# A change to a kernel

A Trainium2 kernel in raw Bass. Each change is traced through the code before it is run; then its result is given, and at the end why.

## The inputs

From the reference program:

~~~python
kernel_name = 'mk_flamingo_gated_d4_seqx_r8_942a25'
~~~

The reference program's inputs, by name, type and shape:

~~~text
x: float32 [32, 128, 128]
ctx_1024: float32 [32, 128, 128]
mask_BxSxS2_if1: int32 [32, 128, 128]
mask_1x1xSxS2_bf1: bool [1, 1, 128, 128]
g_xattn: float32 [4]
g_ffn: float32 [4]
L0_xattn_w_q: float32 [128, 128]
L0_xattn_w_k: float32 [128, 128]
L0_xattn_w_v: float32 [128, 128]
L0_xattn_w_o: float32 [128, 128]
L0_xattn_b_o: float32 [128]
L0_ffn_gate_w: float32 [8, 128]
L0_ffn_gate_bias: float32 [8]
L0_ffn_w1: float32 [8, 128, 128]
L0_ffn_w3: float32 [8, 128, 128]
L0_ffn_w2: float32 [8, 128, 128]
L0_ffn_sw1: float32 [256, 128]
L0_ffn_sw3: float32 [256, 128]
L0_ffn_sw2: float32 [128, 256]
L1_xattn_Wq: float32 [128, 128]
L1_xattn_bq: float32 [128]
L1_xattn_Wk: float32 [128, 128]
L1_xattn_bk: float32 [128]
L1_xattn_Wv: float32 [128, 128]
L1_xattn_bv: float32 [128]
L1_xattn_Wo: float32 [128, 128]
L1_xattn_bo: float32 [128]
L1_ffn_Wq: float32 [16, 64, 128]
L1_ffn_Wk: float32 [16, 64, 128]
L1_ffn_Wv: float32 [8, 64, 128]
L1_ffn_Ws: float32 [16, 8, 128]
L1_ffn_Wd: float32 [16, 8, 128]
L1_ffn_Wo: float32 [8, 128, 64]
L2_xattn_ig_kernel: float32 [384, 4]
L2_xattn_ig_bias: float32 [4]
L2_xattn_fg_kernel: float32 [384, 4]
L2_xattn_fg_bias: float32 [4]
L2_xattn_outnorm_weight: float32 [4, 32]
L2_ffn_w1: float32 [512, 128]
L2_ffn_conv_w: float32 [512, 1, 3]
L2_ffn_conv_b: float32 [512]
L2_ffn_w2: float32 [128, 512]
L3_xattn_Wq: float32 [128, 128]
L3_xattn_bq: float32 [128]
L3_xattn_Wk: float32 [128, 128]
L3_xattn_bk: float32 [128]
L3_xattn_Wv: float32 [128, 128]
L3_xattn_bv: float32 [128]
L3_xattn_Wo: float32 [128, 128]
L3_xattn_bo: float32 [128]
L3_xattn_W1: float32 [128, 512]
L3_xattn_b1: float32 [512]
L3_xattn_W2: float32 [512, 128]
L3_xattn_b2: float32 [128]
L3_xattn_ln1_g: float32 [128]
L3_xattn_ln1_b: float32 [128]
L3_xattn_ln2_g: float32 [128]
L3_xattn_ln2_b: float32 [128]
L3_ffn_gate_w: float32 [16, 128]
L3_ffn_bias_e: float32 [16]
L3_ffn_up_w: float32 [16, 64, 128]
L3_ffn_down_w: float32 [16, 128, 64]
L3_ffn_shared_up: float32 [256, 128]
L3_ffn_shared_down: float32 [128, 256]
~~~

## The kernel

This version passes the check below. Parts that the changes do not touch are left out, as marked.

~~~python
from contextlib import ExitStack
import numpy as np
import concourse.bass as bass
from concourse import mybir
F32 = mybir.dt.float32
BF16 = mybir.dt.bfloat16
I32 = mybir.dt.int32
U8 = mybir.dt.uint8
ALU = mybir.AluOpType
ACT = mybir.ActivationFunctionType
AX = mybir.AxisListType
B, S, D = 32, 128, 128
G = 2
LANES = 2
TURNS = B // (G * LANES)
T = G * S
H, DH = 16, 8
HQ = 4
NEG = -1.0e30
LN_EPS = 1e-5
E0, F0 = 8, 2
E1, D1 = 8, 64
NH2, DH2 = 4, 32
F2 = 512
# ... lines 25 to 36 left out
def weave(*lanes):
    heads = [[next(g), n, g] for n, g in enumerate(lanes)]
    while heads:
        head = min(heads, key=lambda h: (h[0], h[1]))
        beat = next(head[2], None)
# ... lines 42 to 50 left out
    def n(self, i, j=0):
        return i * self.per + j + 1
class Ticks:
# ... lines 54 to 57 left out
    def up(self, k):
        self.n[k] += 1
# ... lines 60 to 66 stand in the diff
        wq1=128, bq1=1, wk1=128, bk1=1, wv1=128, wo1=128,
        sq1=H * D1, sk1=H * D1, sv1=E1 * D1, sg1=2 * H * E1, so1=E1 * D1 // 128 * 128,
        gk2=3 * 2 * NH2, gb2=2 * NH2, nw2=128, cw1=F2, conv=3 * F2, cw2=F2,
# ... lines 70 to 73 left out
    at, cols = 0, {}
    for name, n in sizes.items():
        cols[name] = (at, n)
        at += n
    return cols, at
COLS, NCOLS = weight_columns()
BIAS_ROWS = dict(bo0=(0, 0), bv1=(0, 128), bo1=(0, 256), bv3=(0, 384), bo3=(32, 0), fb2_3=(32, 128), convb=(64, 0))
def b3(ap, n=G):
    return ap.rearrange("p (b c) -> p b c", b=n)
def bc(ap, axis, n):
    a = ap.unsqueeze(axis)
    shape = list(a.shape)
    shape[axis] = n
    return a.broadcast_to(shape)
def cols(n, width=128):
    return slice(n * width, (n + 1) * width)
def build(nc, x_in, ctx_in, ctxT_in, mask0_in, mask1_in, w_in, pick_in, out):
    with ExitStack() as ctx:
        def sb(name, cols, dt=F32, parts=128):
            return ctx.enter_context(nc.sbuf_tensor(name, [parts, cols], dt))
        def pair(name, cols, dt=F32):
            return [sb(f"{name}_{k}", cols, dt) for k in range(LANES)]
        def sem(name):
            return ctx.enter_context(nc.semaphore(name))
        def signal(name, per):
            return Signal([sem(f"{name}_{k}") for k in range(LANES)], per)
        s_w1, s_w2 = sem("w1_loaded"), sem("w2_loaded")
        s_setup, s_gates, s_rows = sem("setup"), sem("gates"), sem("rows")
        s_wsum, s_wtot, s_quant = sem("wsum"), sem("wtot"), sem("quant")
        ctx_ld, x_ld, out_st = signal("ctx_ld", 48), signal("x_ld", 16), signal("out_st", 16)
        x_up = signal("x_up", 8)
# ... lines 105 to 114 stand in the diff
        ac_ps, th_ok, h_ok = signal("ac_ps", 20), signal("th_ok", 10), signal("h_ok", 20)
        gp_ok, gT_ps, gT_ok = signal("gp_ok", 2), signal("gT_ps", 2), signal("gT_ok", 2)
        wd_ps, hw_ok = signal("wd_ps", 16), signal("hw_ok", 16)
        g1_ps, g1_ok, t1_ok = signal("g1_ps", 1), signal("g1_ok", 1), signal("t1_ok", 1)
        tile_ps, tile_ok = signal("tile_ps", 22), signal("tile_ok", 22)
        mv_ok, rc_ok, oa_ok, m4_ok = signal("mv_ok", 4), signal("rc_ok", 8), signal("oa_ok", 8), signal("m4_ok", 8)
        u_ok, uT_ps, uT_ok = signal("u_ok", 2), signal("uT_ps", 2), signal("uT_ok", 2)
        g2_ps, sp_ok, lf_ok, cu_ps = (signal(n, 1) for n in ("g2_ps", "sp_ok", "lf_ok", "cu_ps"))
        dg_ok, a_ps, an_ok, d_ok = (signal(n, 4) for n in ("dg_ok", "a_ps", "an_ok", "d_ok"))
        c_ps, c_ok, cT_ps, cT_ok = (signal(n, 4) for n in ("c_ps", "c_ok", "cT_ps", "cT_ok"))
# ... lines 125 to 131 stand in the diff
            return wt[:, start + a:start + (n if b is None else b)]
        m1_ld = sb("m1_ld", 128, U8)
        identb, ones, causb = sb("identb", 128, BF16), sb("ones", 128), sb("causb", 128, BF16)
        mb1 = sb("mb1", 128, BF16)
        onesb, rowsb = sb("onesb", 128, BF16), sb("rowsb", 512, BF16, 67)
        tg = sb("tg", 8)
        half = sb("half", 8)
        bq1s = sb("bq1s", 2)
        wstat = sb("wstat", 8)
        wconv = w("conv")
        w2b = w("cw1", 0, F2 // 2).bitcast(BF16)
        ident = w("ident")
        pick0b = sb("pick0b", E0, BF16)
        pick3b = sb("pick3b", E3 // 2 * 128, BF16, 3 * E3)
        qk = pair("qk", 2 * 8 * T)
# ... lines 147 to 149 left out
        m_ld, mb0 = pair("m_ld", T, I32), pair("mb0", T, BF16)
        x, ctxN, ctxT, xn, xnT = (pair(n, T) for n in ("x", "ctxN", "ctxT", "xn", "xnT"))
        va, oa = pair("va", G * H * (D1 + 1)), pair("oa", G * H * D1)
        pv1 = pair("pv1", G * E1 * D1)
        U = pair("U", E1 * D1)
        gs, gm, gt = (pair(n, G * 256) for n in ("gs", "gm", "gt"))
        prod = pair("prod", 2 * 1024)
        P, PT = pair("P", 2 * 512), pair("PT", 2 * 512)
        nm = pair("nm", 16)
# ... lines 159 to 165 stand in the diff
        gw1, gw2 = [o[:, 0:512] for o in oa], [o[:, 512:1024] for o in oa]
        r2 = [v[:, 0:G * F2 // 2].bitcast(BF16) for v in va]
# ... lines 168 to 174 stand in the diff
            return pe.matmul(acc, onesb[row:row + 3, :], rowsb[row:row + 3, col:col + n], start=False, stop=True)
        def pe_turn(pe, k, i, j, src, n):
# ... lines 177 to 180 left out
        def pe_small_attention(pe, k, i, s):
# ... lines 182 to 189 left out
            pe.matmul(bank(k, 0)[:, 0:T], wk, ctxT[k][:, :], start=True, stop=True).then_inc(k_ps[k], 1)
# ... lines 191 to 195 left out
            e.then_inc(v_ps[k], 1)
            yield t0 + 0.1 * span
            pe_turn(pe, k, i, (XN_A0, XN_A1)[s], xn[k], 2)
# ... lines 199 to 246 stand in the diff
                e = pe.transpose(bank(k, 0)[:, cols(b)], oa[k][:, cols(b)], ident)
            e.then_inc(oT_ps[k], 1)
            yield t0 + 0.95 * span
            pe.wait_ge(oT_ok[k], oT_ok.n(i, s))
            for b in range(G):
                o = bank(k, 1)[:, cols(b)]
# ... lines 253 to 258 stand in the diff
            pe_turn(pe, k, i, XN_M0, xn[k], 0)
            yield t0 + 0.1 * span
# ... lines 261 to 264 left out
            for n in range(E0 + F0):
# ... lines 266 to 270 left out
                first = 2 if n % 2 == 0 else 0
# ... lines 272 to 303 left out
        def pe_switched_attention(pe, k, i):
            t0, span = begins(k, i, SW), SPAN[SW]
            qA, kA = qk[k][:, 0:8 * T], qk[k][:, 8 * T:16 * T]
            v4 = va[k][:, :].rearrange("p (b h d) -> p b h d", b=G, h=H)
# ... lines 308 to 318 left out
            for n in range(16):
# ... lines 320 to 322 left out
                if n in (2, 3):
                    pe.wait_ge(tile_ok[k], tile_ok.n(i, 0 + n - 2))
                if n >= 4:
# ... lines 326 to 365 stand in the diff
                if b == 1:
                    pe.wait_ge(uT_ok[k], uT_ok.n(i, 0))
                for n in range(4):
                    e = pe.transpose(bank(k, 0)[:, cols(n)], U[k][:, cols(n)], ident)
# ... lines 370 to 377 left out
        def pe_mlstm(pe, k, i):
            t0, span = begins(k, i, ML), SPAN[ML]
            NGK = 2 * NH2
            v4 = va[k][:, 0:G * NH2 * (DH2 + 1)].rearrange("p (b h d) -> p b h d", b=G, h=NH2)
# ... lines 382 to 395 left out
            for s in range(6):
                slot = t0 + (0.3 + 0.09 * s) * span
# ... lines 398 to 549 left out
            pe_sum_tiles(pe, k, i, 1, "down3", hw_ok.n(i, 15))
        def pe_quantise(pe):
# ... lines 552 to 558 stand in the diff
                yield from pe_mixture0(pe, k, i)
                yield from pe_small_attention(pe, k, i, 1)
# ... lines 561 to 563 left out
                yield from pe_wide_attention(pe, k, i)
                yield from pe_mixture3(pe, k, i)
# ... lines 566 to 578 stand in the diff
            if u >= 2:
                act.wait_ge(o_ps[k], o_ps.n(i, n - 2))
            act.activation(PT[k][:, 512 * (u % 2):512 * (u % 2) + maps * 128], bank(k, 2)[:, 0:maps * 128],
                           ACT.Copy).then_inc(pT_ok[k], 1)
        def act_small_attention(act, k, i, s):
            stage = (A0, A1)[s]
# ... lines 585 to 605 stand in the diff
        def act_mixture0(act, k, i):
            t0, span = begins(k, i, M0), SPAN[M0]
            sc = gs[k][:, 0:G * E0]
            yield t0 + 0.08 * span
            act_turned(act, k, i, XN_M0, 0)
            for n in range(E0 + F0):
                if n == 1:
                    yield t0 + 0.13 * span
                    act.wait_ge(lg_ok[k], lg_ok.n(i))
                    act.activation(sc, sc, ACT.Exp).then_inc(sg_ok[k], 1)
                yield t0 + (0.12 + 0.055 * n) * span
                act.wait_ge(ac_ps[k], ac_ps.n(i, n))
                act.activation(th[k][n % 4][:, 0:T], bank(k, 2 if n % 2 == 0 else 0)[:, 0:T], ACT.Tanh,
                               scale=0.5).then_inc(th_ok[k], 1)
            yield t0 + 0.72 * span
            act_gates_turned(act, k, i, 0, 3 * E0)
        def act_gates_turned(act, k, i, s, rows):
            act.wait_ge(gT_ps[k], gT_ps.n(i, s))
            act.activation(gateT[k][0:rows, :], bank(k, 2)[:, 0:T // 2].bitcast(BF16)[0:rows, :], ACT.Copy).then_inc(gT_ok[k], 1)
        def act_switched_attention(act, k, i):
            t0, span = begins(k, i, SW), SPAN[SW]
            qA, kA = qk[k][:, 0:8 * T], qk[k][:, 8 * T:16 * T]
# ... lines 628 to 631 left out
            act.activation(gs[k][:, :], bank(k, 1)[:, :], ACT.Copy).then_inc(g1_ok[k], 1)
            for b in range(G):
                act.wait_ge(tile_ps[k], tile_ps.n(i, 0 + b))
                act.activation(pv1[k][:, cols(b, 512)], bank(k, 2 + b)[:, :], ACT.Copy, scale=0.5).then_inc(tile_ok[k], 1)
            act.wait_ge(g1_ok[k], g1_ok.n(i))
            act.activation(gt[k][:, :], gs[k][:, :], ACT.Tanh, scale=0.5).then_inc(t1_ok[k], 1)
            for n in range(16):
                yield t0 + (0.075 + 0.007 * n) * span
# ... lines 640 to 660 stand in the diff
                act.activation(pv1[k][:, cols(b, 512)], bank(k, 0)[:, :], ACT.Copy).then_inc(uT_ok[k], 1)
        def act_mlstm(act, k, i):
# ... lines 663 to 666 left out
            v4 = va[k][:, 0:G * NH2 * (DH2 + 1)].rearrange("p (b h d) -> p b h d", b=G, h=NH2)
# ... lines 668 to 673 left out
            act.activation(ab, ab, ACT.Exp, scale=-1.0).then_inc(at.up(k), 1)
# ... lines 675 to 678 left out
            for s in range(6):
                slot = t0 + (0.32 + 0.09 * s) * span
                if 1 <= s < 5:
# ... lines 682 to 686 left out
                    for b in range(G):
                        e = act.activation(P[k][:, 512 * (h % 2) + 128 * b:][:, 0:128], bank(k, h % 2)[:, cols(b)], ACT.Exp,
                                           bias=nm[k][:, 2 * h + b:2 * h + b + 1])
# ... lines 690 to 697 left out
        def act_conv_ffn(act, k, i):
# ... lines 699 to 702 left out
            for s in range(3):
                if s < 2:
                    yield t0 + (0.3 + 0.2 * s) * span
                    act.wait_ge(hb_ps[k], hb_ps.n(i, s))
                    act.activation(th[k][s], bank(k, 1 + s)[:, :], ACT.Tanh, scale=0.5).then_inc(hb_th[k], 1)
                if s >= 1:
# ... lines 709 to 711 left out
                    act.activation(r2T[k][:, cols(b, F2)], bank(k, 3)[:, 0:256].bitcast(BF16), ACT.Copy).then_inc(rT_ok[k], 1)
        def act_wide_attention(act, k, i):
            t0, span = begins(k, i, WA), SPAN[WA]
            qA, kA = qk[k][:, 0:T], qk[k][:, 8 * T:9 * T]
            yield t0 + 0.02 * span
            act.wait_ge(k_ps[k], k_ps.n(i, 2))
            act.activation(kA, bank(k, 0)[:, 0:T], ACT.Identity, bias=w("bk3")).then_inc(k_ok[k], 1)
            yield t0 + 0.12 * span
            act_turned(act, k, i, XN_WA, 2)
            yield t0 + 0.16 * span
# ... lines 722 to 728 stand in the diff
            act.wait_ge(oT_ps[k], oT_ps.n(i, 2))
            act.activation(oT[k][:, :], bank(k, 1)[:, 0:T], ACT.Copy).then_inc(oT_ok[k], 1)
            yield t0 + 0.67 * span
            act_turned(act, k, i, XN_WA2, 2)
            for n in range(4):
                yield t0 + (0.71 + 0.01 * n) * span
                act.wait_ge(tile_ps[k], tile_ps.n(i, 18 + n))
                act.activation(qk[k][:, cols(2 + n, T)], bank(k, (1, 3, 0, 2)[n])[:, 0:T], ACT.Relu,
                               bias=w("fb1_3", n, n + 1)).then_inc(tile_ok[k], 1)
# ... lines 738 to 797 left out
        def dve_top(dve, k, src, width, reps, mask, work1, work2, rev):
# ... lines 799 to 802 left out
            for rep in range(reps):
# ... lines 804 to 807 left out
                dve.tensor_tensor(a3, c3, bc(r, 2, width), ALU.is_equal).then_inc(vt.up(k), 1)
                yield
                dve.wait_ge(vt[k], vt.n[k])
                dve.tensor_tensor(a3, a3, bc(rev, 1, n), ALU.mult).then_inc(vt.up(k), 1)
                dve.wait_ge(vt[k], vt.n[k])
                dve.tensor_reduce(r, a3, AX.X, ALU.max).then_inc(vt.up(k), 1)
                yield
                dve.wait_ge(vt[k], vt.n[k])
                dve.tensor_tensor(a3, a3, bc(r, 2, width), ALU.is_equal).then_inc(vt.up(k), 1)
# ... lines 817 to 820 left out
                if rep == 0:
                    dve.tensor_copy(mask, work1).then_inc(vt.up(k), 1)
# ... lines 823 to 832 stand in the diff
                e = dve.tensor_scalar(m, m, -NEG / 10, None, ALU.min)
            e.then_inc(nm_ok[k], 1)
        def dve_small_attention(dve, k, i, s):
# ... lines 836 to 839 left out
            if s == 0:
# ... lines 841 to 846 left out
                dve.tensor_scalar(mb0[k][:, :], m_ld[k][:, :], 0.0, NEG, ALU.is_equal, ALU.mult)
# ... lines 848 to 887 stand in the diff
                              ALU.mult).then_inc(o_ok[k], 1)
        def dve_mixture0(dve, k, i):
            t0, span = begins(k, i, M0), SPAN[M0]
            ne = G * E0
# ... lines 892 to 962 left out
        def dve_switched_attention(dve, k, i):
# ... lines 964 to 1006 left out
            def mix_values(b, h):
                sums = []
                for hh in (h, h + 2):
                    p = product(bc(mix[:, b, 0, hh:hh + 2, :], 2, D1), bc(pv4[:, b, :, :], 1, 2), "p (h d e) -> p h d e",
                                h=2, e=E1)
                    sums.append((len(made) - 1, v4[:, b, hh:hh + 2, 0:D1], p))
                for s in sums:
                    total(*s)
            def mix_outputs(b, ex):
                sums = []
                for x_ in (ex, ex + 1):
                    p = product(o4[:, b, :, :], bc(sel[:, b, 1, :, x_], 1, D1), "p (d h) -> p d h", h=H)
                    sums.append((len(made) - 1, u3[:, x_, :], p))
                for s in sums:
                    total(*s)
            for n in range(4):
                yield t0 + (0.14 + 0.05 * n) * span
# ... lines 1024 to 1054 stand in the diff
                if n == 0:
                    dve.wait_ge(oa_ok[k], oa_ok.n(i, 7))
                    dve.wait_ge(m4_ok[k], m4_ok.n(i, 7))
                    dve.wait_ge(uT_ps[k], uT_ps.n(i, 0))
                mix_outputs(1, 2 * n)
            dve.memset(sm[k][:, 31:32], 0.0).then_inc(u_ok[k], 1)
            yield t0 + 0.995 * span
            dve_gated_add(dve, k, i, SW, Y_SW, 1)
        def dve_mlstm(dve, k, i):
# ... lines 1064 to 1069 left out
            v4 = va[k][:, 0:G * NH2 * (DH2 + 1)].rearrange("p (b h d) -> p b h d", b=G, h=NH2)
# ... lines 1071 to 1214 left out
        def dve_wide_attention(dve, k, i):
# ... lines 1216 to 1225 left out
            dve.wait_ge(v_ps[k], v_ps.n(i, 2))
            dve.tensor_copy(v3[:, :, 0:D], b3(bank(k, 1)[:, 0:T])).then_inc(v_ok[k], 1)
            yield t0 + 0.15 * span
            dve.wait_ge(xn_ok[k], xn_ok.n(i, XN_WA))
# ... lines 1230 to 1236 stand in the diff
            dve.wait_ge(o_ps[k], o_ps.n(i, 24))
            dve.reciprocal(rec, o3[:, :, D]).then_inc(vt.up(k), 1)
            dve.wait_ge(vt[k], vt.n[k])
            dve.tensor_tensor(b3(oa[k][:, 0:T]), o3[:, :, 0:D], bc(rec, 2, D), ALU.mult).then_inc(o_ok[k], 1)
# ... lines 1241 to 1250 left out
            dve.tensor_tensor(n3, n3, bc(w("g1_3"), 1, G), ALU.mult).then_inc(vt.up(k), 1)
# ... lines 1252 to 1326 left out
        def dve_setup(dve):
# ... lines 1328 to 1334 left out
            dve.wait_ge(s_w1, 48)
            dve.tensor_copy(identb[:, :], ident)
# ... lines 1337 to 1342 stand in the diff
            for m in range(3):
                pick = w("part3", m, m + 1)[0:67, :]
# ... lines 1345 to 1355 left out
            dve.memset(wstat[:, 0:1], 0.0).then_inc(s_setup, 1)
            dve.wait_ge(s_setup, 1)
        def dve_quantise(dve):
            steps = Ticks([sem("quant_step")])
            yield 60.0
            dve.wait_ge(s_w2, 16)
            dve.tensor_scalar(bq1s[:, 1:2], w("bq3"), D ** -0.5, None, ALU.mult)
            for n, name in enumerate(("cw1", "cw2")):
                c = 4 * n
                yield 60.0 + 2 * n
# ... lines 1366 to 1372 stand in the diff
                dve.tensor_scalar(w(name), w(name), wstat[:, c + 2:c + 3], ROUND, ALU.mult, ALU.add).then_inc(steps.up(0), 1)
                dve.wait_ge(steps[0], steps.n[0])
                dve.tensor_scalar(w(name), w(name), ROUND, 1.0, ALU.subtract, ALU.min).then_inc(steps.up(0), 1)
                dve.wait_ge(steps[0], steps.n[0])
                dve.tensor_scalar(w(name), w(name), -1.0, None, ALU.max).then_inc(steps.up(0), 1)
                dve.wait_ge(steps[0], steps.n[0])
            yield 65.0
            dve.tensor_scalar(wstat[:, 7:8], wstat[:, 4:5], 0.5, tg[:, 6:7], ALU.mult, ALU.mult)
            for c in range(3):
                dve.scalar_tensor_tensor(wconv[:, cols(c, F2)], w("cw1"), wstat[:, 0:1], wconv[:, cols(c, F2)], ALU.mult,
                                         ALU.mult).then_inc(steps.up(0), 1)
            dve.wait_ge(steps[0], steps.n[0])
# ... lines 1385 to 1426 left out
        def _(sp):
# ... lines 1428 to 1435 left out
            first = COLS["sq1"][0]
# ... lines 1437 to 1444 left out
            for i in range(TURNS):
                for k in range(LANES):
# ... lines 1447 to 1453 left out
                    sp.dma_start(out[n:n + G, :, :].rearrange("b t c -> t b c"), b3(y_st[k])).then_inc(out_st[k], 16)
            for k in range(LANES):
                sp.wait_ge(out_st[k], 16 * TURNS)
def pack_weights(v):
# ... lines 1458 to 1465 left out
    p = np.arange(128)
    f = {k: np.asarray(a) for k, a in v.items()}
    parts = dict(
# ... lines 1469 to 1475 stand in the diff
        pick0=np.tile(np.eye(E0, dtype=np.float32), (128 // E0, 1)),
        gates=row(np.concatenate([f["g_xattn"], f["g_ffn"]])),
# ... lines 1478 to 1507 left out
    rows = dict(bo0=f["L0_xattn_b_o"], bv1=f["L1_xattn_bv"], bo1=f["L1_xattn_bo"], bv3=f["L3_xattn_bv"],
# ... lines 1509 to 1517 left out
    ctx = np.asarray(inputs["ctx_1024"])
# ... lines 1519 to 1533 left out
~~~

## The check

Each version is built for the chip and then run in the instruction-level simulator with its race detector on. The run must end, and the outputs must be finite and agree with the reference within bounds. A version can fail by a data race, a semaphore race, a deadlock, NaN or inf, wrong values, a read of memory that it has not written, or a refusal by the build. The simulator fills memory that was never written with NaN and refuses most reads of bytes that still belong to an earlier tile.

## Change 1, to the kernel above

~~~diff
--- before.py
+++ after.py
@@ -60,7 +60,7 @@
         return self.sems[k]
 def weight_columns():
     sizes = dict(
-        ident=128, causal=128, triu=128, head16=H, rev8=8, rev4=4, rev16=16, rows=512, part3=3, pick0=E0,
+        ident=128, causal=128, triu=128, head4=4, rev8=8, rev4=4, rev16=16, rows=512, part3=3, pick0=E0,
         gates=8,
         wq0=128, wk0=128, wv0=128, wo0=128,
         gw0=E0, gb0=E0, w1_0=(E0 + F0) * 128, w3_0=(E0 + F0) * 128, w2_0=(E0 + F0) * 128,
@@ -105,10 +105,11 @@
         ve, pw = signal("ve", 11), signal("pw", 11)
         xn_ok, xnT_ps, xnT_ok = signal("xn_ok", 9), signal("xnT_ps", 9), signal("xnT_ok", 9)
         y_ps = signal("y_ps", 8)
-        k_ps, k_ok, km_ok = signal("k_ps", 3), signal("k_ok", 3), signal("km_ok", 8)
+        k_ps, k_ok = signal("k_ps", 3), signal("k_ok", 3)
         v_ps, v_ok = signal("v_ps", 3), signal("v_ok", 3)
         q_ps, q_ok = signal("q_ps", 3), signal("q_ok", 3)
-        s_ps, nm_ok, p_ok = signal("s_ps", 25), signal("nm_ok", 25), signal("p_ok", 25)
+        s_ps, nm_ok, p_ok = signal("s_ps", 13), signal("nm_ok", 13), signal("p_ok", 25)
+        ov_ok, ot_ps = signal("ov_ok", 4), signal("ot_ps", 4)
         pT_ps, pT_ok, o_ps = signal("pT_ps", 25), signal("pT_ok", 25), signal("o_ps", 25)
         o_ok, oT_ps, oT_ok = signal("o_ok", 5), signal("oT_ps", 3), signal("oT_ok", 3)
         lg_ps, lg_ok, sg_ok = signal("lg_ps", 2), signal("lg_ok", 1), signal("sg_ok", 2)
@@ -125,7 +126,7 @@
         h_ps, en_ok, ee_ok, hn_ok = (signal(n, 4) for n in ("h_ps", "en_ok", "ee_ok", "hn_ok"))
         hb_ps, hb_th, r2_ok, rT_ps, rT_ok = (signal(n, 2) for n in ("hb_ps", "hb_th", "r2_ok", "rT_ps", "rT_ok"))
         vt, at, = Ticks([sem(f"dve_step_{k}") for k in range(LANES)]), Ticks([sem(f"act_step_{k}") for k in range(LANES)])
-        banks = [ctx.enter_context(nc.psum_tensor(f"bank{i}", [128, 512], F32)) for i in range(8)]
+        banks = [ctx.enter_context(nc.psum_tensor(f"banks{i}", [128, 1024], F32)) for i in range(4)]
         wt = sb("w_sb", NCOLS)
         def w(name, a=0, b=None):
             start, n = COLS[name]
@@ -159,7 +160,8 @@
         st, mv, rs = pair("st", 6 * G), pair("mv", 2 * G), pair("rs", 16)
         sm, tp = pair("sm", 32), pair("tp", 64)
         y_st = [w("cw2", k * T, (k + 1) * T) for k in range(LANES)]
-        kT = [p[:, 0:T] for p in prod]
+        bkm = sb("bkm", 4)
+        oTu = [o[:, 1024:1536] for o in oa]
         qT = [g[:, 0:T] for g in gs]
         oT = xnT
         th = [[p[:, cols(n, 512)] for n in range(4)] for p in prod]
@@ -168,7 +170,9 @@
         r2T = [v[:, G * F2 // 2:G * F2].bitcast(BF16) for v in va]
         xqT = [g[:, 0:G * 130].rearrange("p (b t) -> p b t", t=130) for g in gt]
         def bank(k, n):
-            return banks[4 * k + n]
+            return banks[2 * k + n // 2][:, cols(n % 2, 512)]
+        def bank_pair(k):
+            return banks[2 * k][:, :]
         def add_bias(pe, acc, name):
             row, col = BIAS_ROWS[name]
             n = acc.shape[1]
@@ -199,48 +203,61 @@
             yield t0 + 0.12 * span
             pe.wait_ge(xnT_ok[k], xnT_ok.n(i, (XN_A0, XN_A1)[s]))
             pe.matmul(bank(k, 3)[:, 0:T], wq, xnT[k][:, :], start=True, stop=True).then_inc(q_ps[k], 1)
-            km = qk[k][:, :].rearrange("p (b h t) -> p b h t", b=G, h=H)
-            v4 = va[k][:, 0:G * H * (DH + 1)].rearrange("p (b h d) -> p b h d", b=G, h=H)
-            O = bank(k, 3)
-            for u in range(10):
-                slot = t0 + (0.16 + 0.075 * u) * span
-                n = 8 * s + u
-                if u < 8:
+            km = qk[k][:, 0:G * 512].rearrange("p (b n) -> p b n", b=G)
+            v4 = va[k][:, 0:G * H * 32].rearrange("p (b h d) -> p b h d", b=G, h=H)
+            def scores(p):
+                b, first = p // 2, 2 * (p % 2)
+                if p == 0:
+                    pe.wait_ge(q_ok[k], q_ok.n(i, s))
+                    pe.wait_ge(k_ok[k], k_ok.n(i, s))
+                    pe.wait_ge(v_ok[k], v_ok.n(i, s))
+                else:
+                    pe.wait_ge(p_ok[k], p_ok.n(i, 8 * s + 2 * p - 1))
+                for c in range(2):
+                    rows = cols(first + c, 32)
+                    pe.matmul(bank(k, c), qT[k][rows, cols(b)], km[rows, b, :], start=True, stop=False, skip_group_check=True)
+                mask = mb0[k][:, cols(b)] if s == 0 else mb1[:, :]
+                for c in range(2):
+                    e = pe.matmul(bank(k, c), identb[:, :], bc(mask, 1, HQ), start=False, stop=True, skip_group_check=True)
+                e.then_inc(s_ps[k], 1)
+            def values(u):
+                b, g = divmod(u, 4)
+                pe.wait_ge(pT_ok[k], pT_ok.n(i, 8 * s + u))
+                if u == 4:
+                    pe.wait_ge(ov_ok[k], ov_ok.n(i, 2 * s))
+                for j in range(HQ):
+                    e = pe.matmul(bank(k, 3)[32 * j:32 * j + 32, cols(g)], v4[:, b, HQ * g + j, :],
+                                  PT[k][:, 512 * (u % 2) + 128 * j:][:, 0:128], start=True, stop=True,
+                                  tile_position=(0, 32 * j))
+                e.then_inc(o_ps[k], 1)
+            def turn_out(b):
+                pe.wait_ge(ov_ok[k], ov_ok.n(i, 2 * s + b))
+                pe.wait_ge(pT_ok[k], pT_ok.n(i, 8 * s + 4 * b + 3))
+                for g in range(4):
+                    e = pe.transpose(bank(k, 2)[:, cols(g)], oTu[k][:, cols(g)], ident)
+                e.then_inc(ot_ps[k], 1)
+            for p in range(5):
+                slot, beat = t0 + (0.16 + 0.15 * p) * span, 0.15 * span
+                if p >= 1:
                     yield slot
-                    b, r = divmod(u, 4)
-                    if u == 0:
-                        pe.wait_ge(q_ok[k], q_ok.n(i, s))
-                    if u == 1:
-                        pe.wait_ge(v_ok[k], v_ok.n(i, s))
-                    if u >= 2:
-                        pe.wait_ge(p_ok[k], p_ok.n(i, n - 2))
-                    if b == 0:
-                        pe.wait_ge(km_ok[k], km_ok.n(i, 4 * s + r))
-                    o = bank(k, u % 2)[:, :]
-                    pe.matmul(o, qT[k][:, cols(b)], km[:, b, HQ * r:HQ * r + HQ, :], start=True, stop=False,
-                              skip_group_check=True)
-                    mask = mb0[k][:, cols(b)] if s == 0 else mb1[:, :]
-                    pe.matmul(o, identb[:, :], bc(mask, 1, HQ), start=False, stop=True,
-                              skip_group_check=True).then_inc(s_ps[k], 1)
-                if 1 <= u < 9:
-                    yield slot + 0.02 * span
-                    pe.wait_ge(p_ok[k], p_ok.n(i, n - 1))
-                    if u >= 2:
-                        pe.wait_ge(pT_ok[k], pT_ok.n(i, n - 2))
-                    for j in range(HQ):
-                        e = pe.transpose(bank(k, 2)[:, cols(j)], P[k][:, 512 * ((u - 1) % 2) + 128 * j:][:, 0:128], ident)
-                    e.then_inc(pT_ps[k], 1)
-                if u >= 2:
-                    yield slot + 0.04 * span
-                    b, r = divmod(u - 2, 4)
-                    pe.wait_ge(pT_ok[k], pT_ok.n(i, n - 2))
-                    if u == 6:
+                    if p == 3:
                         pe.wait_ge(o_ok[k], o_ok.n(i, 2 * s))
-                    for j in range(HQ):
-                        h = HQ * r + j
-                        e = pe.matmul(O[:, h * 9:h * 9 + 9], PT[k][:, 512 * (u % 2) + 128 * j:][:, 0:128], v4[:, b, h, :],
-                                      start=True, stop=True)
-                    e.then_inc(o_ps[k], 1)
+                    pe_turn_map(pe, k, i, 8 * s, 2 * p - 2)
+                if p < 4:
+                    yield slot + 0.1 * beat
+                    scores(p)
+                if p >= 1:
+                    yield slot + 0.35 * beat
+                    values(2 * p - 2)
+                    yield slot + 0.4 * beat
+                    pe_turn_map(pe, k, i, 8 * s, 2 * p - 1)
+                    yield slot + 0.75 * beat
+                    values(2 * p - 1)
+                if p == 2:
+                    yield slot + 0.95 * beat
+                    turn_out(0)
+            yield t0 + 0.9 * span
+            turn_out(1)
             yield t0 + 0.92 * span
             pe.wait_ge(o_ok[k], o_ok.n(i, 2 * s + 1))
             for b in range(G):
@@ -253,6 +270,13 @@
                 pe.matmul(o, oT[k][:, cols(b)], wo, start=True, stop=False)
                 e = add_bias(pe, o, ("bo0", "bo1")[s])
             e.then_inc(y_ps[k], 1)
+        def pe_turn_map(pe, k, i, first, u):
+            pe.wait_ge(p_ok[k], p_ok.n(i, first + u))
+            if u >= 1:
+                pe.wait_ge(pT_ok[k], pT_ok.n(i, first + u - 1))
+            for j in range(HQ):
+                e = pe.transpose(bank(k, 2)[:, cols(j)], P[k][:, 512 * (u % 2) + 128 * j:][:, 0:128], ident)
+            e.then_inc(pT_ps[k], 1)
         def pe_mixture0(pe, k, i):
             t0, span = begins(k, i, M0), SPAN[M0]
             yield t0 + 0.06 * span
@@ -326,40 +350,44 @@
                     pe.wait_ge(tile_ok[k], tile_ok.n(i, 2 + n - 4))
                 pe.matmul(bank(k, n % 4)[:, 0:T], w(("sq1", "sk1")[n % 2], n // 2 * 128, (n // 2 + 1) * 128), xnT[k][:, :],
                           start=True, stop=True).then_inc(tile_ps[k], 1)
-            for u in range(10):
-                slot = t0 + (0.34 + 0.058 * u) * span
-                if u < 8:
+            def scores(p):
+                b, half = divmod(p, 2)
+                if p == 0:
+                    pe.wait_ge(tile_ok[k], tile_ok.n(i, 17))
+                else:
+                    pe.wait_ge(p_ok[k], p_ok.n(i, 16 + 2 * p - 1))
+                for j in range(HQ):
+                    c = (HQ * half + j) * T + b * 128
+                    for r in range(2):
+                        rows = cols(r, 64)
+                        e = pe.matmul(bank(k, r)[:, cols(j)], qA[rows, c:c + 128], kA[rows, c:c + 128],
+                                      start=j == 0, stop=True, skip_group_check=True)
+                e.then_inc(s_ps[k], 1)
+            def values(u):
+                b, g = divmod(u, 4)
+                pe.wait_ge(pT_ok[k], pT_ok.n(i, 16 + u))
+                pe.wait_ge(mv_ok[k], mv_ok.n(i, 2 * b + g // 2))
+                if u >= 1:
+                    pe.wait_ge(oa_ok[k], oa_ok.n(i, u - 1))
+                for j in range(HQ):
+                    e = pe.matmul(bank(k, 3)[:, j * 65:j * 65 + 65], PT[k][:, 512 * (u % 2) + 128 * j:][:, 0:128],
+                                  v4[:, b, 8 * (g // 2) + 2 * j + g % 2, :], start=True, stop=True)
+                e.then_inc(o_ps[k], 1)
+            for p in range(5):
+                slot, beat = t0 + (0.34 + 0.116 * p) * span, 0.116 * span
+                if p >= 1:
                     yield slot
-                    b, g = divmod(u, 4)
-                    rows = slice(64 * (g % 2), 64 * (g % 2) + 64)
-                    if u == 0:
-                        pe.wait_ge(tile_ok[k], tile_ok.n(i, 17))
-                    if u >= 2:
-                        pe.wait_ge(p_ok[k], p_ok.n(i, 16 + u - 2))
-                    for j in range(HQ):
-                        c = (HQ * (g // 2) + j) * T + b * 128
-                        e = pe.matmul(bank(k, u % 2)[:, cols(j)], qA[rows, c:c + 128], kA[rows, c:c + 128],
-                                      start=j == 0, stop=True, skip_group_check=True)
-                    e.then_inc(s_ps[k], 1)
-                if 1 <= u < 9:
-                    yield slot + 0.01 * span
-                    pe.wait_ge(p_ok[k], p_ok.n(i, 16 + u - 1))
-                    if u >= 2:
-                        pe.wait_ge(pT_ok[k], pT_ok.n(i, 16 + u - 2))
-                    for j in range(HQ):
-                        e = pe.transpose(bank(k, 2)[:, cols(j)], P[k][:, 512 * ((u - 1) % 2) + 128 * j:][:, 0:128], ident)
-                    e.then_inc(pT_ps[k], 1)
-                if u >= 2:
-                    yield slot + 0.02 * span
-                    b, g = divmod(u - 2, 4)
-                    pe.wait_ge(pT_ok[k], pT_ok.n(i, 16 + u - 2))
-                    pe.wait_ge(mv_ok[k], mv_ok.n(i, 2 * b + g // 2))
-                    if u >= 3:
-                        pe.wait_ge(oa_ok[k], oa_ok.n(i, u - 3))
-                    for j in range(HQ):
-                        e = pe.matmul(bank(k, 3)[:, j * 65:j * 65 + 65], PT[k][:, 512 * (u % 2) + 128 * j:][:, 0:128],
-                                      v4[:, b, 8 * (g // 2) + 2 * j + g % 2, :], start=True, stop=True)
-                    e.then_inc(o_ps[k], 1)
+                    pe_turn_map(pe, k, i, 16, 2 * p - 2)
+                if p < 4:
+                    yield slot + 0.1 * beat
+                    scores(p)
+                if p >= 1:
+                    yield slot + 0.35 * beat
+                    values(2 * p - 2)
+                    yield slot + 0.4 * beat
+                    pe_turn_map(pe, k, i, 16, 2 * p - 1)
+                    yield slot + 0.75 * beat
+                    values(2 * p - 1)
             for b in range(G):
                 yield t0 + (0.8 + 0.17 * b) * span
                 pe.wait_ge(u_ok[k], u_ok.n(i, b))
@@ -552,7 +580,7 @@
             for n in range(2):
                 yield 60.0 + n
                 pe.wait_ge(s_wsum, n + 1)
-                pe.matmul(banks[7][:, 0:1], ones[:, :], wstat[:, 4 * n + 1:4 * n + 2], start=True, stop=True).then_inc(s_wtot, 1)
+                pe.matmul(bank(1, 3)[:, 0:1], ones[:, :], wstat[:, 4 * n + 1:4 * n + 2], start=True, stop=True).then_inc(s_wtot, 1)
         def pe_lane(pe, k):
             for i in range(TURNS):
                 yield from pe_small_attention(pe, k, i, 0)
@@ -566,13 +594,13 @@
         def act_turned(act, k, i, j, n):
             act.wait_ge(xnT_ps[k], xnT_ps.n(i, j))
             act.activation(xnT[k][:, :], bank(k, n)[:, 0:T], ACT.Copy).then_inc(xnT_ok[k], 1)
-        def act_map(act, k, i, n, u, bank_, maps):
-            act.wait_ge(nm_ok[k], nm_ok.n(i, n))
+        def act_map(act, k, i, n, pair, u, bank_, maps):
+            act.wait_ge(nm_ok[k], nm_ok.n(i, pair))
             if u >= 2:
                 act.wait_ge(pT_ps[k], pT_ps.n(i, n - 2))
             for j in range(maps):
-                e = act.activation(P[k][:, 512 * (u % 2) + 128 * j:][:, 0:128], bank_[:, cols(j)], ACT.Exp,
-                                   bias=nm[k][:, 4 * (u % 4) + j:4 * (u % 4) + j + 1])
+                m = 4 * (u % 4) + j
+                e = act.activation(P[k][:, 512 * (u % 2) + 128 * j:][:, 0:128], bank_[:, cols(j)], ACT.Exp, bias=nm[k][:, m:m + 1])
             e.then_inc(p_ok[k], 1)
         def act_map_turned(act, k, i, n, u, maps):
             act.wait_ge(pT_ps[k], pT_ps.n(i, n))
@@ -585,21 +613,40 @@
             t0, span = begins(k, i, stage), SPAN[stage]
             yield t0 + 0.02 * span
             act.wait_ge(k_ps[k], k_ps.n(i, s))
-            act.activation(kT[k], bank(k, 0)[:, 0:T], ACT.Identity, bias=0.0 if s == 0 else w("bk1")).then_inc(k_ok[k], 1)
+            km = qk[k][:, 0:G * 512].rearrange("p (b j t) -> p b j t", b=G, j=HQ)
+            for j in range(HQ):
+                e = act.activation(km[:, :, j, :], b3(bank(k, 0)[:, 0:T]), ACT.Identity, scale=w("head4", j, j + 1),
+                                   bias=0.0 if s == 0 else bkm[:, j:j + 1])
+            e.then_inc(k_ok[k], 1)
             yield t0 + 0.11 * span
             act_turned(act, k, i, (XN_A0, XN_A1)[s], 2)
             yield t0 + 0.14 * span
             act.wait_ge(q_ps[k], q_ps.n(i, s))
             act.activation(qT[k], bank(k, 3)[:, 0:T], ACT.Identity, scale=DH ** -0.5,
                            bias=0.0 if s == 0 else bq1s[:, 0:1]).then_inc(q_ok[k], 1)
-            for u in range(9):
-                slot = t0 + (0.19 + 0.075 * u) * span
-                if u < 8:
-                    yield slot
-                    act_map(act, k, i, 8 * s + u, u, bank(k, u % 2), HQ)
-                if u >= 1:
-                    yield slot + 0.03 * span
-                    act_map_turned(act, k, i, 8 * s + u - 1, u - 1, HQ)
+            def gather_out(b):
+                act.wait_ge(o_ps[k], o_ps.n(i, 8 * s + 4 * b + 3))
+                act.activation(oTu[k], bank(k, 3), ACT.Copy).then_inc(ov_ok[k], 1)
+            for p in range(5):
+                slot, beat = t0 + (0.16 + 0.15 * p) * span, 0.15 * span
+                if p >= 1:
+                    yield slot + 0.15 * beat
+                    act_map_turned(act, k, i, 8 * s + 2 * p - 2, 2 * p - 2, HQ)
+                if p < 4:
+                    yield slot + 0.45 * beat
+                    act_map(act, k, i, 8 * s + 2 * p, 4 * s + p, 2 * p, bank(k, 0), HQ)
+                if p >= 1:
+                    yield slot + 0.6 * beat
+                    act_map_turned(act, k, i, 8 * s + 2 * p - 1, 2 * p - 1, HQ)
+                if p < 4:
+                    yield slot + 0.65 * beat
+                    act_map(act, k, i, 8 * s + 2 * p + 1, 4 * s + p, 2 * p + 1, bank(k, 1), HQ)
+                if p == 2:
+                    yield slot + 0.8 * beat
+                    gather_out(0)
+            yield t0 + 0.885 * span
+            act.wait_ge(ot_ps[k], ot_ps.n(i, 2 * s))
+            gather_out(1)
             yield t0 + 0.93 * span
             act.wait_ge(oT_ps[k], oT_ps.n(i, s))
             act.activation(oT[k][:, :], bank(k, 0)[:, 0:T], ACT.Copy).then_inc(oT_ok[k], 1)
@@ -640,21 +687,31 @@
                 act.wait_ge(tile_ps[k], tile_ps.n(i, 2 + n))
                 act.activation((qA, kA)[n % 2][:, cols(n // 2, T)], bank(k, n % 4)[:, 0:T], ACT.Copy,
                                scale=(D1 ** -0.5, 1.0)[n % 2]).then_inc(tile_ok[k], 1)
-            for u in range(10):
-                slot = t0 + (0.355 + 0.058 * u) * span
-                if u < 8:
-                    yield slot
-                    act_map(act, k, i, 16 + u, u, bank(k, u % 2), HQ)
-                if 1 <= u < 9:
-                    yield slot + 0.015 * span
-                    act_map_turned(act, k, i, 16 + u - 1, u - 1, HQ)
-                if u >= 2:
-                    yield slot + 0.03 * span
-                    b, g = divmod(u - 2, 4)
-                    act.wait_ge(rc_ok[k], rc_ok.n(i, u - 2))
-                    o3 = bank(k, 3)[:, 0:HQ * 65].rearrange("p (h d) -> p h d", h=HQ)
-                    dst = oa[k][:, :].rearrange("p (b g j r d) -> p b g j r d", b=G, g=2, j=HQ, r=2)[:, b, g // 2, :, g % 2, :]
-                    act.activation(dst, o3[:, :, 0:D1], ACT.Copy).then_inc(oa_ok[k], 1)
+            def keep_out(u):
+                b, g = divmod(u, 4)
+                act.wait_ge(rc_ok[k], rc_ok.n(i, u))
+                o3 = bank(k, 3)[:, 0:HQ * 65].rearrange("p (h d) -> p h d", h=HQ)
+                dst = oa[k][:, :].rearrange("p (b g j r d) -> p b g j r d", b=G, g=2, j=HQ, r=2)[:, b, g // 2, :, g % 2, :]
+                act.activation(dst, o3[:, :, 0:D1], ACT.Copy).then_inc(oa_ok[k], 1)
+            for p in range(5):
+                slot, beat = t0 + (0.34 + 0.116 * p) * span, 0.116 * span
+                if p >= 1:
+                    yield slot + 0.15 * beat
+                    act_map_turned(act, k, i, 16 + 2 * p - 2, 2 * p - 2, HQ)
+                if p < 4:
+                    yield slot + 0.45 * beat
+                    act_map(act, k, i, 16 + 2 * p, 8 + p, 2 * p, bank(k, 0), HQ)
+                if p >= 1:
+                    yield slot + 0.5 * beat
+                    keep_out(2 * p - 2)
+                    yield slot + 0.6 * beat
+                    act_map_turned(act, k, i, 16 + 2 * p - 1, 2 * p - 1, HQ)
+                if p < 4:
+                    yield slot + 0.65 * beat
+                    act_map(act, k, i, 16 + 2 * p + 1, 8 + p, 2 * p + 1, bank(k, 1), HQ)
+                if p >= 1:
+                    yield slot + 0.9 * beat
+                    keep_out(2 * p - 1)
             for b in range(G):
                 yield t0 + (0.81 + 0.17 * b) * span
                 act.wait_ge(uT_ps[k], uT_ps.n(i, b))
@@ -722,7 +779,7 @@
             act.wait_ge(q_ps[k], q_ps.n(i, 2))
             act.activation(qA, bank(k, 3)[:, 0:T], ACT.Identity, scale=D ** -0.5, bias=bq1s[:, 1:2]).then_inc(q_ok[k], 1)
             yield t0 + 0.25 * span
-            act_map(act, k, i, 24, 0, bank(k, 0), G)
+            act_map(act, k, i, 24, 12, 0, bank(k, 0), G)
             yield t0 + 0.3 * span
             act_map_turned(act, k, i, 24, 0, G)
             yield t0 + 0.42 * span
@@ -823,10 +880,10 @@
                 else:
                     dve.tensor_tensor(mask, mask, work1, ALU.add).then_inc(vt.up(k), 1)
                 yield
-        def dve_max(dve, k, i, n, u, b_, maps, clamp):
-            m = nm[k][:, 4 * (u % 4):4 * (u % 4) + maps]
+        def dve_max(dve, k, i, n, first, scores, maps, clamp):
+            m = nm[k][:, first:first + maps]
             dve.wait_ge(s_ps[k], s_ps.n(i, n))
-            e = dve.tensor_reduce(m, b3(b_[:, 0:maps * 128], maps), AX.X, ALU.max, negate=True)
+            e = dve.tensor_reduce(m, b3(scores[:, 0:maps * 128], maps), AX.X, ALU.max, negate=True)
             if clamp:
                 e.then_inc(vt.up(k), 1)
                 dve.wait_ge(vt[k], vt.n[k])
@@ -848,40 +905,29 @@
             else:
                 dve.wait_ge(x_up[k], x_up.n(i, stage - 1))
             next(ln)
-            v4 = va[k][:, 0:G * H * (DH + 1)].rearrange("p (b h d) -> p b h d", b=G, h=H)
+            v4 = va[k][:, 0:G * H * 32].rearrange("p (b h d) -> p b h d", b=G, h=H)
+            dve.memset(va[k][:, 0:G * H * 32], 0.0).then_inc(vt.up(k), 1)
+            dve.wait_ge(vt[k], vt.n[k])
             dve.memset(v4[:, :, :, DH], 1.0)
-            yield t0 + 0.03 * span
-            dve.wait_ge(k_ok[k], k_ok.n(i, s))
-            km = qk[k][:, :].rearrange("p (b h t) -> p b h t", b=G, h=H)
-            for h in range(4):
-                e = dve.tensor_scalar(km[:, :, h, :], b3(kT[k]), w("head16", h, h + 1), None, ALU.mult)
-            e.then_inc(km_ok[k], 1)
+            dve.wait_ge(v_ps[k], v_ps.n(i, s))
+            dve.tensor_copy(v4[:, :, :, 0:DH].rearrange("p b h d -> p (b h) d"),
+                            bank(k, 1)[:, 0:T].rearrange("p (n d) -> p n d", d=DH)).then_inc(v_ok[k], 1)
             yield t0 + 0.05 * span
             next(ln, None)
-            for r in range(1, 4):
-                yield t0 + (0.08 + 0.03 * r) * span
-                for h in range(4 * r, 4 * r + 4):
-                    e = dve.tensor_scalar(km[:, :, h, :], b3(kT[k]), w("head16", h, h + 1), None, ALU.mult)
-                e.then_inc(km_ok[k], 1)
-                if r == 1:
-                    dve.wait_ge(v_ps[k], v_ps.n(i, s))
-                    dve.tensor_copy(v4[:, :, :, 0:DH].rearrange("p b h d -> p (b h) d"),
-                                    bank(k, 1)[:, 0:T].rearrange("p (n d) -> p n d", d=DH)).then_inc(v_ok[k], 1)
-            O = bank(k, 3)
-            o3 = O[:, 0:H * 9].rearrange("p (h d) -> p h d", h=H)
-            for u in range(8):
-                yield t0 + (0.18 + 0.075 * u) * span
-                dve_max(dve, k, i, 8 * s + u, u, bank(k, u % 2), HQ, s == 0)
-                if u == 5:
-                    yield t0 + (0.23 + 0.075 * u) * span
-                    dve_small_out(dve, k, i, s, 0, o3)
+            for p in range(4):
+                if p == 3:
+                    yield t0 + (0.16 + 0.15 * p - 0.002) * span
+                    dve_small_out(dve, k, i, s, 0)
+                yield t0 + (0.16 + 0.15 * p + 0.045) * span
+                dve_max(dve, k, i, 4 * s + p, 8 * (p % 2), bank_pair(k), 8, s == 0)
             yield t0 + 0.91 * span
-            dve_small_out(dve, k, i, s, 1, o3)
+            dve_small_out(dve, k, i, s, 1)
             yield t0 + 0.99 * span
             dve_gated_add(dve, k, i, stage, (Y_A0, Y_A1)[s], 1)
-        def dve_small_out(dve, k, i, s, b, o3):
+        def dve_small_out(dve, k, i, s, b):
             rec = sm[k][:, cols(b, H)]
-            dve.wait_ge(o_ps[k], o_ps.n(i, 8 * s + 4 * b + 3))
+            o3 = bank(k, 2).rearrange("p (h d) -> p h d", h=H)
+            dve.wait_ge(ot_ps[k], ot_ps.n(i, 2 * s + b))
             dve.reciprocal(rec, o3[:, :, DH]).then_inc(vt.up(k), 1)
             dve.wait_ge(vt[k], vt.n[k])
             dve.tensor_tensor(oa[k][:, cols(b)].rearrange("p (h d) -> p h d", h=H), o3[:, :, 0:DH], bc(rec, 2, DH),
@@ -1024,31 +1070,40 @@
                 mix_values(0, 4 * n)
                 if n % 2:
                     dve.memset(sm[k][:, 31:32], 0.0).then_inc(mv_ok[k], 1)
-            for u in range(10):
-                slot = t0 + (0.35 + 0.058 * u) * span
-                if u < 8:
-                    yield slot
-                    dve_max(dve, k, i, 16 + u, u, bank(k, u % 2), HQ, False)
-                if u >= 2:
-                    yield slot + 0.01 * span
-                    b, g = divmod(u - 2, 4)
-                    o3 = bank(k, 3)[:, 0:HQ * 65].rearrange("p (h d) -> p h d", h=HQ)
-                    rec = sm[k][:, cols(u % 4, HQ)]
-                    m4 = gm[k][:, :].rearrange("p (b s g j r e) -> p b s g j r e", b=G, s=2, g=2, j=HQ, r=2)[:, b, 1, g // 2, :, g % 2, :]
-                    dve.wait_ge(o_ps[k], o_ps.n(i, 16 + u - 2))
-                    dve.reciprocal(rec, o3[:, :, D1]).then_inc(rc_ok[k], 1)
-                    dve.wait_ge(rc_ok[k], rc_ok.n(i, u - 2))
-                    dve.tensor_tensor(m4, m4, bc(rec, 2, E1), ALU.mult).then_inc(m4_ok[k], 1)
-                yield slot + 0.02 * span
-                if u < 4:
-                    mix_values(1, 4 * u)
-                    if u % 2:
-                        dve.memset(sm[k][:, 31:32], 0.0).then_inc(mv_ok[k], 1)
-                elif 6 <= u < 10:
-                    if u == 6:
+            def denominators(u):
+                b, g = divmod(u, 4)
+                o3 = bank(k, 3)[:, 0:HQ * 65].rearrange("p (h d) -> p h d", h=HQ)
+                rec = sm[k][:, cols(u % 4, HQ)]
+                m4 = gm[k][:, :].rearrange("p (b s g j r e) -> p b s g j r e", b=G, s=2, g=2, j=HQ, r=2)[:, b, 1, g // 2, :, g % 2, :]
+                dve.wait_ge(o_ps[k], o_ps.n(i, 16 + u))
+                dve.reciprocal(rec, o3[:, :, D1]).then_inc(rc_ok[k], 1)
+                dve.wait_ge(rc_ok[k], rc_ok.n(i, u))
+                dve.tensor_tensor(m4, m4, bc(rec, 2, E1), ALU.mult).then_inc(m4_ok[k], 1)
+            for p in range(5):
+                slot, beat = t0 + (0.34 + 0.116 * p) * span, 0.116 * span
+                if p < 4:
+                    yield slot + 0.3 * beat
+                    dve_max(dve, k, i, 8 + p, 8 * (p % 2), bank_pair(k), 8, False)
+                if p >= 1:
+                    yield slot + 0.45 * beat
+                    denominators(2 * p - 2)
+                yield slot + 0.5 * beat
+                if p < 2:
+                    mix_values(1, 8 * p)
+                elif p >= 3:
+                    if p == 3:
                         dve.wait_ge(oa_ok[k], oa_ok.n(i, 3))
                         dve.wait_ge(m4_ok[k], m4_ok.n(i, 3))
-                    mix_outputs(0, 2 * (u - 6))
+                    mix_outputs(0, 4 * (p - 3))
+                if p >= 1:
+                    yield slot + 0.85 * beat
+                    denominators(2 * p - 1)
+                yield slot + 0.9 * beat
+                if p < 2:
+                    mix_values(1, 8 * p + 4)
+                    dve.memset(sm[k][:, 31:32], 0.0).then_inc(mv_ok[k], 1)
+                elif p >= 3:
+                    mix_outputs(0, 4 * (p - 3) + 2)
             dve.memset(sm[k][:, 31:32], 0.0).then_inc(u_ok[k], 1)
             for n in range(4):
                 yield t0 + (0.92 + 0.015 * n) * span
@@ -1230,7 +1285,7 @@
             dve.wait_ge(xnT_ps[k], xnT_ps.n(i, XN_WA))
             dve.scalar_tensor_tensor(xn[k][:, :], ctxN[k][:, :], 2.0, xn[k][:, :], ALU.mult, ALU.add).then_inc(vt.up(k), 1)
             yield t0 + 0.23 * span
-            dve_max(dve, k, i, 24, 0, bank(k, 0), G, False)
+            dve_max(dve, k, i, 12, 0, bank(k, 0), G, False)
             yield t0 + 0.36 * span
             o3 = bank(k, 3)[:, 0:258].rearrange("p (b d) -> p b d", b=2)
             rec = sm[k][:, 0:G]
@@ -1337,6 +1392,8 @@
             dve.tensor_copy(causb[:, :], w("causal"))
             dve.tensor_scalar(mb1[:, :], m1_ld[:, :], 0.0, NEG, ALU.is_equal, ALU.mult)
             dve.tensor_scalar(bq1s[:, 0:1], w("bq1"), DH ** -0.5, None, ALU.mult)
+            for j in range(HQ):
+                dve.tensor_tensor(bkm[:, j:j + 1], w("bk1"), w("head4", j, j + 1), ALU.mult)
             dve.tensor_copy(pick0b[:, :], w("pick0"))
             dve.tensor_copy(pick3b[:, :], pick_ld)
             dve.tensor_copy(part, rest).then_inc(s_rows, 1)
@@ -1366,7 +1423,7 @@
                 dve.tensor_reduce(wstat[:, c + 1:c + 2], w(name), AX.X, ALU.add, apply_absolute_value=True).then_inc(s_wsum, 1)
                 yield 61.0 + 2 * n
                 dve.wait_ge(s_wtot, n + 1)
-                dve.tensor_scalar(wstat[:, c:c + 1], banks[7][:, 0:1], 1.0 / (D * F2), 1e-5, ALU.mult, ALU.max).then_inc(steps.up(0), 1)
+                dve.tensor_scalar(wstat[:, c:c + 1], bank(1, 3)[:, 0:1], 1.0 / (D * F2), 1e-5, ALU.mult, ALU.max).then_inc(steps.up(0), 1)
                 dve.wait_ge(steps[0], steps.n[0])
                 dve.reciprocal(wstat[:, c + 2:c + 3], wstat[:, c:c + 1]).then_inc(steps.up(0), 1)
                 dve.wait_ge(steps[0], steps.n[0])
@@ -1469,7 +1526,7 @@
         ident=np.eye(128, dtype=np.float32),
         causal=np.where(p[None, :] <= p[:, None], 0.0, NEG).astype(np.float32),
         triu=(p[:, None] <= p[None, :]).astype(np.float32),
-        head16=(p[:, None] // DH == np.arange(H)[None, :]).astype(np.float32),
+        head4=(p[:, None] % 32 // DH == np.arange(4)[None, :]).astype(np.float32),
         rev8=row(np.arange(8, 0, -1, dtype=np.float32)), rev4=row(np.arange(4, 0, -1, dtype=np.float32)),
         rev16=row(np.arange(16, 0, -1, dtype=np.float32)),
         rows=np.zeros((128, 512), np.float32), part3=(p[:, None] % 32 == np.arange(3)[None, :]).astype(np.float32),
~~~

### Trace

1. Hunks in order.
- `head16` becomes `head4`, so NCOLS falls by 12.
- `km_ok` goes. `s_ps`/`nm_ok` drop from 25 to 13 per turn. `ov_ok` and `ot_ps` arrive at 4.
- PSUM becomes four `[128, 1024]` tensors, with `bank` and `bank_pair`.
- `bkm` is added, `kT` is removed, and `oTu` is `oa[:, 1024:1536]`.
- PE small attention: 32-row scores in pairs, values into 32-partition column tiles, `turn_out`, and a shared `pe_turn_map`.
- PE switched attention: paired scores. `banks[7]` becomes `bank(1, 3)`.
- ACT: `act_map` takes a pair index, ACT writes `km`, and `gather_out` and `keep_out` are added.
- DVE: maxima 8 wide, `va` zeroed over 1024 columns, output read from bank 2, `denominators`, and mixes regrouped.
- Setup fills `bkm`. Packing writes `head4`.

2. Space and bank map. Four tensors of 4096 bytes are 16 KiB, the whole PSUM partition. Lane 1 bank 3 is `banks[3][:, 512:1024]`, the old bank 7. In SBUF, 4 columns come and 12 go. Each matmul output stays in one 512-column bank. Only the DVE reduce spans two banks, and the Trainium skill (advanced details) says trn2 may read several PSUM banks in one instruction.

3. Are the head indices right? `u = 2p + c`, and `first + c` equals `u % 4`. Pair p=1 uses rows 64:96 and 96:128, so heads 8..11 and 12..15. `head4` keeps row r in block j when `r % 32 // 8 == j`, so head 4g+j is selected. At s=1, ACT gives `k*mask + bk1*mask`, which is the masked biased key. Values use `v4[:, b, HQ * g + j, :]`, matching.

4. Scores are four writes: K=32 into bank 0, K=32 into bank 1, then a K=128 mask into each. The two row tiles target different banks. The accumulations have `start=False`, and no `start=True` on the same bank lands between a bank's score and its mask. Starts 64 and 96 are among the legal 0/32/64/96 of the Trainium skill (TensorE page). No `tile_position` is given here, unlike in `values`. The row-64 operands of the old switched scores also had none. How the builder infers row 96 is not printed, a residual doubt.

5. Values. `v4[...]` is `[128, 32]`, PT is `[128, 128]`, and the output is 32 partitions at 32j, with `tile_position=(0, 32 * j)`. The four column tiles share bank 3 on disjoint quadrants, which that skill allows. Each matmul is complete in itself. For g=0..3 and j=0..3 all 128×512 words are written. Does any column of `va` hold NaN? `dve.memset(va[k][:, 0:G * H * 32], 0.0)` covers 1024 columns, then column DH gets 1.0 after a wait, and 0:DH gets values. All 32 are finite.

6. Transpose back. Bank 3 is `[(j d), query]` per g. Transposed it is `[query, (g j d)]`, 512 = 16×32, so `o3[:, :, DH]` is the denominator of head 4g+j. The layout agrees.

7. Bank 0/1 and `nm` reuse. Scores(p) waits `p_ok` of map 2p−1, the later map of the previous pair. At p=1, s=0 the value is 2. That covers both exponentials and, through `nm_ok`, the reduce. `nm` halves alternate `8 * (p % 2)`, and `m = 4 * (u % 4) + j` gives 0..3, 4..7, 8..11, 12..15. At p=0, `k_ok` frees bank 0 and `v_ok` bank 1.

8. Counts: 4 + 4 + 4 + 1 = 13 pairs. Small uses `4 * s + p`, switched `8 + p`, wide 12. `p_ok`, `pT_ps`, `pT_ok` and `o_ps` keep 8+8+8+1 = 25.

9. Bank 2. `turn_out(0)` waits `pT_ok` for u=3, so ACT has read it. At p=3 PE waits `o_ok.n(i, 2 * s)` before map 4 is turned, closing the DVE read. `turn_out(1)` waits u=7. Bank 3: u=0 follows `q_ok` and u=4 waits `ov_ok.n(i, 2 * s)`. `oTu`: `gather_out(1)` waits `ot_ps` of the first turn. It is disjoint from `oa[:, 0:256]`.

10. Deadlock in small attention, times in fractions of the span. Pair 2: scores .475, max .505, maps .5275 and .5575. Turn map 3 is .52, turned .55, values(3) .5725, gather .58, turn_out .6025, DVE out .608, PE wait .61. Tail: values(7) .8725, gather .885, turn .9, DVE .91, PE .92. Every producer precedes its consumer, across interleaved lanes too. First trip: `q_ok` .14, scores .175.

11. The moved `v_ps` wait now stands before `next(ln, None)`. PE issues the v matmul before its `yield t0 + 0.1 * span` and before `pe_turn`, so v does not need this layer norm. The exact PE and DVE times at stage entry are left out, so a cross-lane inversion cannot be fully excluded.

12. Removed waits: `km_ok` went with the DVE masking. ACT now writes `km` and `k_ok` follows all four activations in ACT's strict FIFO. Scores(0) waits for it. ACT's overwrite is behind `k_ps`, after PE's earlier reads in program order. `bkm` is written in setup beside `bq1s`, which ACT already reads, before `s_rows` and `s_setup`. What holds ACT behind the setup is left out.

13. Switched attention. Scores `.1` of a beat, max `.3`, maps `.45/.65`. Next beat: turn 0, turned `.15`, values `.35`, denominators `.45`, keep `.5`. Then turn `.4`, turned `.6`, values `.75`, denominators `.85`, keep `.9`. Values wait `oa_ok(u-1)`, so bank 3 is released each time. `oa_ok` follows `rc_ok`, so the reciprocal is done as well. The two row tiles at 0 and 64 write banks 0 and 1 separately.

14. Mixes. `mix_values(1, ...)` runs 0, 4 (mv 2) and 8, 12 (mv 3), before u=4 and u=6 need them. `mix_outputs(0, ...)` runs 0, 2 at p=3 and 4, 6 at p=4, after `oa_ok` 3 and `m4_ok` 3. Product order is unchanged, so slot rotation in `made` is the same sequence.

15. Wider buffers. The memset of `va` 0:1024 meets old r2/r2T bytes. Wide attention and the final stage stand between, and `x_up` or the load wait precedes it. Other readers of `oa` 1024:1536 sit mostly in left-out lines; in switched attention `u_ok` closes DVE's reads.

16. Weighing. No failure follows from the printed lines. The riskiest access is bank 2's triple use, closed by `pe.wait_ge(o_ok[k], o_ok.n(i, 2 * s))` before map 4. Remaining doubts are the row-96 operand without a stated tile and the early `v_ps` wait. The forecast is that it passes.

Verdict before the run: it passes the check (chance of passing: 70 in 100).

### Result

The version passed the check. It also gave the right result on a Trainium2 chip.

## Why change 1 passed

A near version deadlocked:

~~~text
DeadlockException: Deadlock detected!
simulate(): machine quiescent with 29 timeline(s) still parked — deadlock:
  core 0 I-12343: parked on SemWait { wait: SyncWait { sync_type: semaphore, id: 150, ant_name: Some("pT_ps_0"), wait_mode: sem_ge_imm, wait_value: Some(5), wait_reg: None }, receive_overhead_ns: 4 }
  core 0 I-130: parked on SemWait { wait: SyncWait { sync_type: semaphore, id: 156, ant_name: Some("o_ok_0"), wait_mode: sem_ge_imm, wait_value: Some(1), wait_reg: None }, receive_overhead_ns: 12 }
[cut]
~~~

From that version to this one:

~~~diff
--- before.py
+++ after.py
@@ -916,9 +916,9 @@
             next(ln, None)
             for p in range(4):
+                if p == 3:
+                    yield t0 + (0.16 + 0.15 * p - 0.002) * span
+                    dve_small_out(dve, k, i, s, 0)
                 yield t0 + (0.16 + 0.15 * p + 0.045) * span
                 dve_max(dve, k, i, 4 * s + p, 8 * (p % 2), bank_pair(k), 8, s == 0)
-                if p == 3:
-                    yield t0 + (0.16 + 0.15 * p + 0.05) * span
-                    dve_small_out(dve, k, i, s, 0)
             yield t0 + 0.91 * span
             dve_small_out(dve, k, i, s, 1)
~~~

The easiest place to break was bank 2, which holds both the turned maps and the turned output. At p == 3 PE issues `pe.wait_ge(o_ok[k], o_ok.n(i, 2 * s))` before turning map 4, and only after that `scores(3)`. So DVE must release bank 2 before it waits for pair 3's scores. This version does so: `dve_small_out(dve, k, i, s, 0)` is at 0.608 of the span, PE's wait at 0.61 and the pair 3 `dve_max` at 0.655.

The near version placed `dve_small_out` after that `dve_max`, at 0.66. DVE then waits `s_ps` for pair 3. PE cannot issue those scores, because it waits for `o_ok`, and `o_ok` is raised only by the `dve_small_out` behind DVE's wait.

The message fits. `o_ok_0` at 1 is `o_ok.n(0, 0)`, lane 0's first release, and I-130 is likely PE's wait. `pT_ps_0` at 5 is `pT_ps.n(0, 4)`, the turn of map 4 that PE never reached; I-12343 is likely ACT. DVE's own `s_ps` wait is not in the printed part of the message. The deciding rule comes from the code: each engine's stream issues in order, so a release must not stand behind a wait that needs it.

The trace in hindsight. The forecast was right. Step 10 decided it: gather at 0.58, `turn_out` at 0.6025, DVE output at 0.608, PE wait at 0.61, all recounted and correct. It did not list the pair 3 maximum at 0.655, the neighbour that deadlocked the near version, but every producer of the DVE output was shown to come earlier. Step 9 closed the data side of bank 2 with the same `o_ok` wait.



The pass settles step 4's doubt over the row-96 operand without a stated tile, on the simulator and on the chip, and step 11's doubt over the earlier `v_ps` wait. Steps 11, 12 and 15 rested partly on left-out lines: stage entry times, what holds ACT behind the setup, and other readers of `oa` and `va`.

To carry over. When a shared PSUM bank gains a release wait on PE, list the releasing engine's instructions in order. Check that none of those ahead of the release waits for something that PE issues only after its own wait.
